# A change to a kernel

A Trainium2 kernel in raw Bass. Each change is traced through the code before it is run; then its result is given, and at the end why.

## The inputs

From the reference program:

~~~python
kernel_name = 'mk_macaron_d2_jaxref_r8_ec32c8'
~~~

The reference program's inputs, by name, type and shape:

~~~text
L0_attn_x: float32 [16, 256, 128]
L0_attn_Wq: float32 [128, 128]
L0_attn_Wk: float32 [128, 128]
L0_attn_Wv: float32 [128, 128]
L0_attn_Wbeta: float32 [16, 128]
L0_attn_bbeta: float32 [16]
L0_attn_Wmix: float32 [16, 128]
L0_attn_bmix: float32 [16]
L0_attn_Wgate: float32 [8, 128]
L0_attn_bgate: float32 [8]
L0_attn_Wout: float32 [128, 128]
L0_attn_bout: float32 [128]
L0_attn_ln_g: float32 [128]
L0_attn_ln_b: float32 [128]
L0_ffn_CB: float32 [128, 128]
L0_ffn_SCB: float32 [128]
L0_ffn_bias: float32 [128]
L1_attn_Wk: float32 [128, 128]
L1_attn_bk: float32 [128]
L1_attn_gk: float32 [128]
L1_attn_betak: float32 [128]
L1_attn_Wq: float32 [128, 128]
L1_attn_bq: float32 [128]
L1_attn_gq: float32 [128]
L1_attn_betaq: float32 [128]
L1_attn_Wv: float32 [128, 128]
L1_attn_bv: float32 [128]
L1_attn_gv: float32 [128]
L1_attn_betav: float32 [128]
L1_ffn_Wq: float32 [128, 128]
L1_ffn_bq: float32 [128]
L1_ffn_Wk: float32 [128, 128]
L1_ffn_bk: float32 [128]
L1_ffn_Wv: float32 [128, 128]
L1_ffn_bv: float32 [128]
L1_ffn_Wo: float32 [128, 128]
L1_ffn_bo: float32 [128]
L1_ffn_router_w: float32 [128, 1]
L1_ffn_router_b: float32 [1]
L1_ffn_W1: float32 [4, 128, 512]
L1_ffn_b1: float32 [4, 512]
L1_ffn_W2: float32 [4, 512, 128]
L1_ffn_b2: float32 [4, 128]
L1_ffn_ln1_g: float32 [128]
L1_ffn_ln1_b: float32 [128]
L1_ffn_ln2_g: float32 [128]
L1_ffn_ln2_b: float32 [128]
~~~

## The kernel

This version passes the check below. Parts that the changes do not touch are left out, as marked.

~~~python
from contextlib import ExitStack
import numpy as np
import concourse.bass as bass
from concourse import mybir
ALU = mybir.AluOpType
ACT = mybir.ActivationFunctionType
AX_X = mybir.AxisListType.X
F32 = mybir.dt.float32
BF16 = mybir.dt.bfloat16
I32 = mybir.dt.int32
P = 128
SEQS, T = 16, 256
TILES = SEQS * T // P
TP = 4
N = TP * P
PAIRS = TILES // TP
# ... lines 17 to 24 left out
PHASES = ("ffn", "linear", "ffn", "experts", "attn", "experts")
# ... lines 26 to 34 left out
PACK = {}
# ... lines 36 to 43 left out
def need(engine, sem, value):
    if not isinstance(value, int) or value > 0:
        engine.wait_ge(sem, value)
class Link:
    def __init__(self, engine, sem, index, per):
        self.engine, self.sem, self.start, self.per, self.k = engine, sem, index * per, per, 0
    def __call__(self, instruction):
        instruction.then_inc(self.sem, 1)
        self.k += 1
        need(self.engine, self.sem, self.start + self.k)
# ... lines 54 to 57 left out
def program(nc, x, pack, rows, w1, w2, out):
    with ExitStack() as ctx:
        def sb(name, shape, dt=F32, scope=ctx):
            return scope.enter_context(nc.sbuf_tensor(name, shape, dt))
        def sem(name):
            return ctx.enter_context(nc.semaphore(name))
# ... lines 64 to 66 left out
        X = sb("X", [P, TILES, P])
# ... lines 68 to 80 left out
        ve2 = sb("ve2", [P, TP])
        rs2 = sb("rs2", [P, TP])
# ... lines 83 to 97 left out
        with ExitStack() as early:
# ... lines 99 to 104 left out
            I1 = sb("I1", [P, 512], scope=early)
# ... lines 106 to 119 left out
            mx = sb("mx", [P, TP, H0], scope=early)
# ... lines 121 to 140 left out
            HG = sb("HG", [P, TP, P], scope=early)
# ... lines 142 to 174 left out
        EG = sb("EG", [P, TP, P])
# ... lines 176 to 186 left out
        setup_done = sem("setup_done")
# ... lines 188 to 194 stand in the diff
            rstd = sem("ffn_rstd")
# ... lines 196 to 244 left out
        class A:
# ... lines 246 to 279 left out
            mx = sem("heads_mx")
# ... lines 281 to 338 left out
        schedule, runs, xp = [], {}, 1
        for name in PHASES:
            schedule.append((name, runs.get(name, 0), xp))
            runs[name] = runs.get(name, 0) + 1
            xp += 1
        def token_stats(dve, src, st_, mv_, ve_, link, var_sem):
# ... lines 345 to 351 left out
            dve.tensor_scalar(ve_[:, :], mv_[:, :, 1], LN_EPS, None, ALU.add).then_inc(var_sem, 1)
        def token_norm(dve, src, dst, mv_, rs_):
# ... lines 354 to 368 stand in the diff
            for n in range(-1, first):
                step(n, n % 2, *stages(n))
# ... lines 371 to 389 stand in the diff
            sp.dma_start(W[:, :], pack).then_inc(w_loaded, 16)
            sp.dma_start(R[:, 0:2, :].rearrange("p r c -> p (r c)"),
                         rows[0:2 * P].partition_broadcast(P)).then_inc(w_loaded, 16)
            for n in range(PAIRS):
                sp.dma_start(X[:, TP * n:TP * n + TP, :],
                             x[N * n:N * n + N, :].rearrange("(t p) c -> p t c", p=P)).then_inc(x_loaded, 16)
            sp.dma_start(R[:, 2:, :].rearrange("p r c -> p (r c)"),
                         rows[2 * P:].partition_broadcast(P)).then_inc(rest_loaded, 16)
            for e in range(EXPERTS):
                sp.dma_start(W1[:, e, :], w1[e]).then_inc(rest_loaded, 16)
                sp.dma_start(W2[:, e, :, :], w2[e].rearrange("(k p) c -> p k c", p=P)).then_inc(rest_loaded, 16)
            def experts(run, xp):
                g8 = 8 * run
                def move_max(n, b, par):
                    written, loaded = (A.mwr0, A.mwr1)[b], (A.ml0, A.ml1)[b]
                    need(sp, (A.m0ev, A.m1ev)[b], n + (g8 + 1))
                    sp.dma_start(scr_m[b].rearrange("s h t -> h s t"), MH[b][:, :, :]).then_inc(written, 16)
                    need(sp, written, n * 16 + (16 * g8 + 16))
                    for a in range(2):
                        r = 64 * a + SLOTS * D1
                        sp.dma_start(QS[par][r:r + 2, b, :, :],
                                     scr_m[b].rearrange("s (g a) t -> a s g t", a=2)[a]).then_inc(loaded, 16)
                def load_parts(n, b, par):
                    for a in range(2):
                        for scr, dst in ((scr_q, QS), (scr_k, KS)):
# ... lines 415 to 421 stand in the diff
                    if pre:
                        need(sp, A.parts, n * 2 + (2 * g8 + 4))
                        need(sp, A.qkl0, n * 64 + 64 * (g8 + 1))
                        need(sp, A.qkl1, n * 64 + 64 * (g8 + 1))
                        for b in range(2):
                            h = slice(T * b, T * b + T)
                            for scr, pt, at, src in ((scr_q, PQ[0], 0, (0, 3)), (scr_q, PQ[0], 3, (0, 2)),
                                                     (scr_q, PQ[0], 5, (0, 1)), (scr_k, PQ[1], 0, (0, 0)),
                                                     (scr_k, PQ[1], 3, (1, 1)), (scr_k, PQ[1], 5, (2, 3))):
                                k = SLOTS - at if at == 5 else (3, 2)[at == 3]
                                if src[1] > src[0]:
                                    s = pt[:, src[0]:src[1], h]
                                else:
                                    s = over(pt[:, src[0]:src[0] + 1, h], [P, k, T])
                                sp.dma_start(scr[b, at:at + k].rearrange("s r t -> r s t"), s).then_inc(A.scr, 16)
                        need(sp, A.scr, n * 192 + 192 * (g8 + 2))
                        if att:
                            need(sp, A.s, n * 32 + (32 * g8 - 16))
                        load_parts(n + 1, 0, other)
                    if mx:
                        move_max(n, 0, par)
                    if pre:
                        if att:
                            need(sp, A.s, n * 32 + 32 * g8)
                        load_parts(n + 1, 1, other)
                if run == 0:
                    sp.wait_ge(A.ones, 1)
                    for b in range(2):
                        for a in range(2):
# ... lines 451 to 462 stand in the diff
        @block.gpsimd
        def _(pool):
# ... lines 465 to 467 left out
            def ffn(run, xp):
                def step(n, par, pre, mid, main):
# ... lines 470 to 482 stand in the diff
                        if post and i == 6:
                            power(L.var2, L.rstd2, n, ve2, rs2)
                        if post and i == 7:
                            need(pool, L.hn, n)
                            pool.tensor_tensor(HG[:, :, :], HN[:, :, :], row4("lng"), ALU.mult).then_inc(L.hg, 1)
                            need(pool, L.hg, n)
                            pool.tensor_tensor(HG[:, :, :], HG[:, :, :], row4("lnb"), ALU.add).then_inc(L.xd, 1)
                        if main:
                            j = n * 8 + i
                            need(pool, L.bcused, j * 3 + 2)
                            need(pool, L.scopied, j * 2 + 1)
                            need(pool, L.av, j - 1)
                            s = SS[i % 2][:, 256:512].rearrange("p (o t) -> p o t", o=1)
                            pool.tensor_tensor(A0[i % 2][:, 2:4, :],
                                               DD0[i % 2][:, 512:1024].rearrange("p (j t) -> p j t", j=2),
                                               over(s, [P, 2, T]), ALU.mult).then_inc(L.a1, 1)
                            need(pool, L.bcused, j * 3 + 3)
                            need(pool, L.scopied, j * 2 + 2)
                            s = SS[i % 2][:, 512:768].rearrange("p (h o t) -> p h o t", h=2, o=1)
# ... lines 502 to 517 stand in the diff
                        need(pool, A.vev, c + 1)
                        need(pool, A.pv, c * 32 - 32)
                        bv = over(row("bv").rearrange("p (o h d) -> p o h d", o=1, h=H1), [P, TP, H1, D1])
                        pool.tensor_tensor(V1[par][:, :, :, 0:D1],
                                           VS[:, :, :].rearrange("p t (h d) -> p t h d", h=H1), bv,
                                           ALU.add).then_inc(A.vcopied, 1)
                    if pre:
                        for h in range(2):
                            need(pool, A.hi, c * 2 + (3 + h))
                            pool.tensor_tensor(qkr[h][:, :], qk32[h][:, :], PQ[h][:, 0, :],
# ... lines 528 to 533 stand in the diff
                            pool.tensor_tensor(PQ[h][:, 2, :], qkr[h][:, :], PQ[h][:, 1, :],
                                               ALU.subtract).then_inc(A.parts, 1)
                    if post:
                        power(A.var2, A.rstd2, c - 1, ve2, rs2)
                    if fin:
                        need(pool, E.norm, c - 3)
                        pool.tensor_tensor(EG[:, :, :], EN[:, :, :], row4("ln2g"), ALU.mult).then_inc(E.g, 1)
                        need(pool, E.g, c - 3)
                        pool.tensor_tensor(EG[:, :, :], EG[:, :, :], row4("ln2b"), ALU.add).then_inc(E.b, 1)
                    if post:
                        need(pool, A.zn, c - 1)
                        pool.tensor_tensor(ZG[:, :, :], ZN[:, :, :], row4("ln1g"), ALU.mult).then_inc(A.zg, 1)
                        need(pool, A.zg, c - 1)
                        need(pool, E.acc, c * 4 - 15)
                        pool.tensor_tensor(XS[par][:, :, :], ZG[:, :, :], row4("ln1b"), ALU.add).then_inc(A.x1, 1)
                    if mx:
                        need(pool, A.norm, c + 1)
# ... lines 551 to 557 stand in the diff
                        pool.memset(V1[b][:, :, :, :], 0.0).then_inc(A.vzero, 1)
                    pool.wait_ge(A.vzero, 2)
# ... lines 560 to 566 stand in the diff
                    return over(R[:, k:k + 3, :].rearrange("p (o k) c -> p o (k c)", o=1), [P, TP, 3 * P])
                def step(n, par, pre, mid, main):
                    other = 1 - par
                    if pre:
                        power(V.var, V.rstd, n + 3, ve, rs)
                    if mid:
                        need(pool, V.norm12, n + 2)
                        w = KQV[other][:, :, :, :].rearrange("p t k c -> p t (k c)")
                        pool.tensor_tensor(w, w, rows3("agk"), ALU.mult).then_inc(V.g, 1)
# ... lines 576 to 588 stand in the diff
                pool.memset(VG[b][:, :, :, :], 0.0).then_inc(consts_done, 1)
# ... lines 590 to 594 left out
            run_phases(pool, {"ffn": ffn, "linear": linear, "experts": experts, "attn": attn})
        @block.scalar
        def _(act):
            def ffn(run, xp):
                def step(n, par, pre, mid, main):
# ... lines 600 to 609 stand in the diff
                            need(act, L.e0, n + 2)
                            act.activation(E1[:, :, :], E0[:, :, :], ACT.Exp).then_inc(L.e1, 1)
                        if (main, pre)[i == 7]:
# ... lines 613 to 619 left out
                        if (i == 0 and post) or (i == 4 and main):
# ... lines 621 to 646 left out
                        if pre and i == 6:
                            need(act, L.bT, n + 2)
                            bt = bank[7][:, :].rearrange("p (b t) -> p b t", b=2)
# ... lines 650 to 656 stand in the diff
# ... lines 657 to 659 left out
# ... lines 660 to 666 stand in the diff
# ... lines 667 to 672 left out
                    for i in range(SLOTS_H):
# ... lines 674 to 677 left out
                        if att:
# ... lines 679 to 696 left out
                        if kind == "W1" and (post, exp, fin)[lag - 2]:
                            relu(n - lag, e, k)
                        if (i == 1 and post) or (i in (9, 17, 25) and att):
                            copy_sums(i)
                        if pre and i == 16:
# ... lines 702 to 708 stand in the diff
                        need(act, V.turned, n + 3)
                        need(act, V.proj, n * 4 + 8)
                        act.activation(YVT[:, :], bank[0][:, :], ACT.Copy).then_inc(V.copied, 1)
                    if main:
                        for t in range(TP):
                            need(act, V.nmx, n * 2 + (1 + t // 2))
                            act.activation(PA[:, t, :], bank[5 + t // 2][:, (t % 2) * T:(t % 2) * T + T], ACT.Exp,
                                           bias=nmx[:, t:t + 1], accum_out=esum[:, t:t + 1]).then_inc(V.e, 1)
                        for u in range(2):
                            need(act, V.pT, n * 2 + (1 + u))
                            act.activation(PAT[u][:, :], bank[3 + u][:, :], ACT.Copy).then_inc(V.pc, 1)
                    if mid:
                        for h in range(2):
# ... lines 722 to 728 stand in the diff
        @block.tensor
        def _(pe):
            ident = wt("ident")
            def ffn(run, xp):
# ... lines 733 to 739 stand in the diff
                        last.then_inc(F.mm, 1)
                    if mid:
                        need(pe, F.norm, n + (8 * run + 2))
# ... lines 743 to 749 stand in the diff
# ... lines 750 to 779 left out
                def turn_sums(n, main, b):
                    for t in (2 * b, 2 * b + 1):
# ... lines 782 to 784 left out
                        elif main:
# ... lines 786 to 789 left out
                        for r in range(4):
# ... lines 791 to 797 stand in the diff
                        after = (n, i + 1, par) if i < 7 else (n + 1, 0, other)
                        after = after if (pre if i == 7 else main) else None
                        if post and i == 0:
                            turn_sums(n, main, 0)
                        if main:
                            decays(n, i, par, 2)
                        if after:
# ... lines 805 to 808 left out
                            scores(*after, 0)
                            decays(*after, 0)
# ... lines 811 to 851 left out
                        if pre and i == 6:
# ... lines 853 to 859 left out
                            for t in range(TP):
# ... lines 861 to 867 stand in the diff
# ... lines 868 to 902 left out
                def project(src, weight, done):
                    for t in range(TP):
# ... lines 905 to 911 stand in the diff
                        return n + (1 - lag + g8) if not isinstance(n, int) else min(max(n - lag + 1, 0), PAIRS) + g8
                    for i in range(SLOTS_H):
                        b, s = i // 16, i % 16
                        q = c * 32 + (i - 32)
                        if att:
# ... lines 917 to 926 left out
                        if mx:
# ... lines 928 to 936 left out
                            last.then_inc(A.mx, 1)
# ... lines 938 to 996 left out
                        if mx and i == 20:
# ... lines 998 to 1003 left out
                        if post and i == 26:
                            need(pe, A.m0ev, upto(0))
# ... lines 1006 to 1016 stand in the diff
                    if main:
                        need(pe, V.kqc, n * 2 + 2)
                        for t in range(TP):
                            last = pe.matmul(bank[5 + t // 2][:, (t % 2) * T:(t % 2) * T + T],
                                             kqT[0][:, t * P:(t + 1) * P],
                                             kqT[1][:, (t // 2) * T:(t // 2) * T + T], start=True, stop=True)
                            if t % 2:
                                last.then_inc(V.s, 1)
                    if pre:
                        need(pe, V.norm, n + 3)
                        for t in range(TP):
                            last = pe.transpose(bank[0][:, t * P:(t + 1) * P], YV[par][:, t, :], ident)
                        last.then_inc(V.turned, 1)
                        need(pe, V.copied, n + 3)
                        a0 = PACK["kqv"][0]
                        for t in range(TP):
                            need(pe, V.biased, n * 4 + (t + 7))
                            pe.matmul(bank[1 + t % 2][:, 0:3 * P], YVT[:, t * P:(t + 1) * P], W[:, a0:a0 + 3 * P],
                                      start=True, stop=True).then_inc(V.proj, 1)
                    if main:
                        need(pe, V.e, n * 4 + 4)
                        for u in range(2):
                            for t in range(TP):
                                last = pe.transpose(bank[3 + u][:, t * P:(t + 1) * P], PA[:, t, u * P:(u + 1) * P],
# ... lines 1041 to 1047 stand in the diff
                                                 KQV[par][:, 2 * (t // 2) + u, 2, :], start=(u == 0), stop=(u == 1))
                        last.then_inc(V.av, 1)
                    if mid:
                        need(pe, V.kqv, n + 2)
                        for h in range(2):
# ... lines 1053 to 1060 stand in the diff
        @block.vector
        def _(dve):
            def xs(n):
                return lambda t: X[:, bass.ds(n * TP + t, 1), :].rearrange("p o c -> p (o c)")
            def ffn(run, xp):
                def step(n, par, pre, mid, main):
                    if mid:
                        need(dve, F.rstd, n + (8 * run + 2))
# ... lines 1069 to 1075 stand in the diff
                    if main:
# ... lines 1077 to 1084 stand in the diff
                    for u in range(2):
                        need(dve, L.pt, n * 4 + (2 * b + u - 3))
                        last = dve.tensor_scalar(den[:, u, :], ps[u][:, :, D0], DEN_EPS, None, ALU.add)
# ... lines 1088 to 1096 left out
                    dve.tensor_tensor(YO[:, 2 * b:2 * b + 2, :].rearrange("p u (h e) -> p (u h) e", e=D0),
                                      pr[:, :, 0, :], pr[:, :, 1, :], ALU.add).then_inc(L.yo, 1)
                def scan(n, i, c):
# ... lines 1100 to 1105 left out
                    dve.tensor_tensor_scan(dst, bank[(3 * i + c) % 2][:, :], (I0 if c < 2 else I1)[:, :], 0.0,
                                           ALU.mult, ALU.add).then_inc(L.bcused, 1)
                def weigh(n, i):
# ... lines 1109 to 1111 left out
                    need(dve, L.av, j - 1)
# ... lines 1113 to 1119 stand in the diff
                        link_gate = Link(dve, L.link_gate, n + 1, 4)
                    if post:
# ... lines 1122 to 1128 stand in the diff
                            r = ROW["bmg"]
                            link_gate(dve.tensor_tensor(MG[:, :, :],
                                                        bank[7][:, 0:TP * 40].rearrange("p (t c) -> p t c", t=TP),
                                                        over(R[:, r:r + 1, 0:40], [P, TP, 40]), ALU.add))
                            mix = MG[:, :, 0:HJ].rearrange("p t (h j) -> p t h j", j=J0)
                            link_gate(dve.tensor_tensor(mx[:, :, :], mix[:, :, :, 0], mix[:, :, :, 1], ALU.max))
                            dve.tensor_tensor(E0[:, :, 0:HJ].rearrange("p t (h j) -> p t h j", j=J0), mix,
                                              over(mx[:, :, :].unsqueeze(3), [P, TP, H0, J0]), ALU.subtract)
                            dve.tensor_scalar(E0[:, :, HJ:40], MG[:, :, HJ:40], -1.0, None,
                                              ALU.mult).then_inc(L.e0, 1)
                        if main:
# ... lines 1140 to 1150 left out
                        if pre and i == 4:
                            need(dve, L.qx, n * 8 + 8)
                            need(dve, L.exp4, n * 4 + 6)
                            dve.scalar_tensor_tensor(out=qf[:, :], in0=ex[:, 0, :], scalar=1.0, in1=re[:, 0, :],
                                                     op0=ALU.min, op1=ALU.add).then_inc(L.qf, 1)
# ... lines 1156 to 1168 left out
                        if pre and i == 5:
                            need(dve, L.exp4, n * 4 + 8)
                            dve.scalar_tensor_tensor(out=kT[other][:, :], in0=ex[:, 1, :], scalar=1.0,
                                                     in1=re[:, 1, :], op0=ALU.min, op1=ALU.add).then_inc(L.qf, 1)
# ... lines 1173 to 1180 left out
                        if post and i == 5:
                            need(dve, L.wo, n)
                            need(dve, L.yr, n)
                            dve.tensor_tensor(HR[:, :, :], tiles(6), YR0[:, :, :], ALU.add).then_inc(L.hr, 1)
                            need(dve, L.hr, n)
                            token_stats(dve, lambda t: HR[:, t, :], st2, mv2, ve2, link_out, L.var2)
                        if post and i == 6:
                            need(dve, L.rstd2, n)
                            token_norm(dve, lambda t: HR[:, t, :], lambda t: HN[:, t, :], mv2, rs2).then_inc(L.hn, 1)
# ... lines 1190 to 1196 left out
                        if main and i == 7:
# ... lines 1198 to 1203 stand in the diff
                        link_post.close()
# ... lines 1205 to 1216 stand in the diff
                def split_max(c, b):
# ... lines 1218 to 1224 left out
                def take(n, e):
# ... lines 1226 to 1228 left out
                    dve.tensor_tensor(YB[:, :, :], tiles(7), row4(f"b2_{e}"), ALU.add).then_inc(E.yused, 1)
# ... lines 1230 to 1245 left out
                def moments(st_, mv_, ve_, link, var_sem):
# ... lines 1247 to 1250 left out
                    dve.tensor_scalar(ve_[:, :], mv_[:, :, 1], LN_EPS, None, ALU.add).then_inc(var_sem, 1)
# ... lines 1252 to 1256 left out
                def masks(n, par, acc):
# ... lines 1258 to 1262 left out
                    link(dve.tensor_reduce(key[0][:, :], KP[:, :, :], AX_X, ALU.add))
                    link(dve.tensor_scalar(key[0][:, :], key[0][:, :], row("rb")[:, 0:1], None, ALU.add))
# ... lines 1265 to 1271 left out
                    for e in range(EXPERTS):
# ... lines 1273 to 1279 stand in the diff
                        link_x = Link(dve, A.link_ln, c + 1, 2)
                    if post:
                        link_n, link_z = Link(dve, A.link_n, c - 2, 4), Link(dve, A.link_z, c - 2, 2)
                    if fin:
# ... lines 1284 to 1293 left out
                    for i in range(SLOTS_H):
                        b, s = i // 16, i % 16
                        if mx:
                            qt, a, g = s // 8, s % 2, s % 8 // 2 * 2
                            need(dve, A.mx, c * 32 + (i + 1))
                            h = 2 * g + a
                            dve.tensor_reduce(NM[:, 2 * b + qt, h:h + 3:2],
# ... lines 1301 to 1307 stand in the diff
                        if pre and i == 3:
# ... lines 1309 to 1311 left out
                        if pre and i == 9:
                            need(dve, A.q, c + 2)
                            need(dve, A.r1, c * 2 + 2)
                            dve.tensor_scalar(qk32[0][:, :], bank[6][:, :], wt("bq")[:, 0:1], SCALE, ALU.add,
                                              ALU.mult).then_inc(A.qev, 1)
                        if att and i == 2:
# ... lines 1318 to 1333 left out
                        if post and i == 14:
                            need(dve, A.wo, c - 1)
                            need(dve, A.yr, c - 1)
                            dve.tensor_tensor(Z[:, :, :], tiles(6), YR1[par][:, :, :], ALU.add).then_inc(A.z, 1)
# ... lines 1338 to 1347 left out
                        if post and i == 21:
                            scale(lambda t: Z[:, t, :], lambda t: ZN[:, t, :], mv2, rs2, (2, 3)).then_inc(A.zn, 1)
# ... lines 1350 to 1358 left out
                        if exp and i == 14:
                            take(n - 3, 0)
                        if fin and i == 15:
# ... lines 1362 to 1364 left out
                        if exp and i == 17:
                            gather(n - 3, other, 0)
                        if exp and i == 22:
                            take(n - 3, 1)
                        if exp and i == 23:
                            gather(n - 3, other, 1)
# ... lines 1371 to 1390 stand in the diff
                        need(dve, V.rstd12, n + 2)
# ... lines 1392 to 1399 left out
                    if main:
# ... lines 1401 to 1405 left out
                    if pre:
                        k = ROW["abk"]
                        need(dve, V.norm12, n + 2)
                        for t in range(TP):
                            need(dve, V.proj, n * 4 + (t + 9))
                            dve.tensor_tensor(RAW[:, t, :, :].rearrange("p k c -> p (k c)"), bank[1 + t % 2][:, 0:3 * P],
                                              R[:, k:k + 3, :].rearrange("p k c -> p (k c)"),
                                              ALU.add).then_inc(V.biased, 1)
# ... lines 1414 to 1419 left out
                        dve.tensor_tensor(mean12[:, :], st12[:, :, 1], st12[:, :, 4], ALU.add)
                        link(dve.tensor_tensor(var12[:, :], st12[:, :, 2], st12[:, :, 5], ALU.add))
                        dve.tensor_tensor(dif12[:, :], dif12[:, :], dif12[:, :], ALU.mult)
                        dve.tensor_scalar(mean12[:, :], mean12[:, :], 0.5, None, ALU.mult)
                        link(dve.tensor_scalar(var12[:, :], var12[:, :], 1.0 / P, LN_EPS, ALU.mult, ALU.add))
                        dve.scalar_tensor_tensor(out=ve12[:, :], in0=dif12[:, :], scalar=0.25, in1=var12[:, :],
                                                 op0=ALU.mult, op1=ALU.add).then_inc(V.var12, 1)
# ... lines 1427 to 1433 stand in the diff
                        need(dve, V.yx, n + 1)
                        for t in range(TP):
                            at = X[:, bass.ds(n * TP + t, 1), :].rearrange("p o c -> p (o c)")
# ... lines 1437 to 1444 stand in the diff
            link(dve.tensor_scalar(row("scb"), row("scb"), 0.5 / 127.0, None, ALU.mult))
            for t in (0, 2):
                dve.tensor_copy(I0[:, t * P:(t + 1) * P], wt("ident"))
            for t in range(TP):
                dve.tensor_copy(I1[:, t * P:(t + 1) * P], wt("ident"))
# ... lines 1450 to 1452 left out
            link(dve.tensor_tensor(rowsel[:, :], a, b, ALU.add))
            link(dve.tensor_tensor(rowsel[:, :], rowsel[:, :], c, ALU.add))
            link(dve.tensor_copy(SEL[:, :, :], over(rowsel[:, :].unsqueeze(2), [P, HJ, P])))
# ... lines 1456 to 1462 stand in the diff
    g = lambda k: np.asarray(a[k], dtype=f)
    pack = np.zeros((P, PACKED), f)
    def put(name, value):
        at, n = PACK[name]
        pack[:, at:at + n] = np.asarray(value).reshape(P, n)
# ... lines 1468 to 1513 left out
~~~

## The check

Each version is built for the chip and then run in the instruction-level simulator with its race detector on. The run must end, and the outputs must be finite and agree with the reference within bounds. A version can fail by a data race, a semaphore race, a deadlock, NaN or inf, wrong values, a read of memory that it has not written, or a refusal by the build. The simulator fills memory that was never written with NaN and refuses most reads of bytes that still belong to an earlier tile. The race detector takes semaphore waits and drains, with what follows from them, as order. Queue order serves between TensorE's matmuls and transposes, except in the row-tile case below; on another engine it does not order a compute instruction's write after an earlier compute instruction's read, whatever the distance. It also counts as data races, when nothing orders them, two engines on one PSUM bank and 32-partition quadrant, reads included; two matmuls from different row tiles of one tiling mode into one bank and quadrant; and two Pool instructions in which different Q7 cores both read or both write the same 16 partitions, the cores being counted from each operand's start partition. A wait on an engine's compute instruction covers its earlier compute instructions. Most reads of SBUF or PSUM bytes last written under another tensor's name are refused, padding included.

## Change 1, to the kernel above

~~~diff
--- before.py
+++ after.py
@@ -188,7 +188,9 @@
         setup_link = sem("setup_link")
         halved = sem("halved")
         consts_done = sem("consts_done")
-        x_done = sem("x_done")
+        x_even, x_odd = sem("x_even"), sem("x_odd")
+        x_of = [(x_even, x_odd)[k % 2] for k in range(len(PHASES) + 1)]
+        base = [(k + 1) // 2 * PAIRS for k in range(len(PHASES) + 1)]
         class F:
             link = sem("ffn_link")
             var = sem("ffn_var")
@@ -354,15 +356,18 @@
             for t in range(TP):
                 last = dve.tensor_scalar(dst(t), src(t), mv_[:, t, 0:1], rs_[:, t:t + 1], ALU.subtract, ALU.mult)
             return last
-        def linear_steps(engine, step):
+        LEADS = {"linear": {i: i - 2 for i in range(PAIRS - 1)}, "experts": {0: -2, 12: -1}}
+        def nothing(i):
+            pass
+        def linear_steps(engine, step, between):
             step(-1, 1, True, False, False)
             step(0, 0, True, True, False)
             with engine.Fori(0, PAIRS // 2 - 1) as it:
                 step(it * 2 + 1, 1, True, True, True)
                 step(it * 2 + 2, 0, True, True, True)
             step(PAIRS - 1, 1, False, True, True)
-            step(PAIRS, 0, False, False, True)
-        def experts_steps(engine, step):
+            step(PAIRS, 0, False, False, True, between)
+        def experts_steps(engine, step, between):
             def stages(n):
                 return [0 <= n - back < PAIRS for back in (-1, 0, 1, 2, 3, 4)]
             first, last = 4, PAIRS - 2
@@ -371,19 +376,39 @@
             with engine.Fori(0, (last - first) // 2) as it:
                 step(it * 2 + first, 0, *stages(first))
                 step(it * 2 + (first + 1), 1, *stages(first))
-            for n in range(last, PAIRS + 4):
+            for n in range(last, PAIRS + 3):
                 step(n, n % 2, *stages(n))
-        def short_steps(engine, step):
-            step(-2, 0, True, False, False)
-            step(-1, 1, True, True, False)
-            with engine.Fori(0, PAIRS // 2 - 1) as it:
-                step(it * 2, 0, True, True, True)
-                step(it * 2 + 1, 1, True, True, True)
-            step(PAIRS - 2, 0, False, True, True)
-            step(PAIRS - 1, 1, False, False, True)
+            step(PAIRS + 3, 1, *stages(PAIRS + 3), between)
+        def short_step(step, n):
+            step(n, n % 2, n + 2 < PAIRS, 0 <= n + 1 < PAIRS, 0 <= n)
+        def short_steps(engine, step, first):
+            for n in range(first, 0):
+                short_step(step, n)
+            if first <= 0:
+                with engine.Fori(0, PAIRS // 2 - 1) as it:
+                    step(it * 2, 0, True, True, True)
+                    step(it * 2 + 1, 1, True, True, True)
+            for n in range(first if first > 0 else PAIRS - 2, PAIRS):
+                short_step(step, n)
         def run_phases(engine, phases):
-            for name, run, xp in schedule:
-                phases[name](run, xp)
+            made, first = None, -2
+            for k, (name, run, xp) in enumerate(schedule):
+                step = made or phases[name](run, xp)
+                lead = LEADS.get(name, {}) if k + 1 < len(schedule) else {}
+                made = None
+                if lead:
+                    after, after_run, after_xp = schedule[k + 1]
+                    made = phases[after](after_run, after_xp)
+                def between(i):
+                    if i in lead:
+                        short_step(made, lead[i])
+                if name == "linear":
+                    linear_steps(engine, step, between)
+                elif name == "experts":
+                    experts_steps(engine, step, between)
+                else:
+                    short_steps(engine, step, first)
+                first = max(lead.values()) + 1 if lead else -2
         block = ctx.enter_context(nc.Block())
         @block.sync
         def _(sp):
@@ -415,7 +440,7 @@
                             sp.dma_start(dst[par][64 * a:64 * a + SLOTS * D1, b, :, :].rearrange("p g t -> p (g t)"),
                                          scr[b, :, 64 * a:64 * a + 64, :].rearrange("s (d g) t -> s d (g t)", d=D1)
                                          ).then_inc((A.qkl0, A.qkl1)[b], 16)
-                def step(n, par, pre, mx, att, post, exp, fin):
+                def step(n, par, pre, mx, att, post, exp, fin, between=nothing):
                     other = 1 - par
                     if att:
                         move_max(n - 1, 1, other)
@@ -451,12 +476,12 @@
                             r = 64 * a + SLOTS * D1
                             sp.dma_start(KS[b][r:r + 2, :, :, :].rearrange("p b g t -> p (b g t)"),
                                          ones[:, :]).then_inc(A.ready, 16)
-                experts_steps(sp, step)
+                experts_steps(sp, step, nothing)
             for name, run, xp in schedule:
                 if name == "experts":
                     experts(run, xp)
             with sp.Fori(0, PAIRS) as n:
-                sp.wait_ge(x_done, n + (8 * schedule[-1][2] + 1))
+                sp.wait_ge(x_of[-1], n + (base[-1] + 1))
                 sp.dma_start(out[bass.ds(n * N, N), :].rearrange("(t p) c -> p t c", p=P),
                              X[:, bass.ds(n * TP, TP), :]).then_inc(stored, 16)
             sp.wait_ge(stored, 16 * PAIRS)
@@ -470,13 +495,13 @@
                     if pre:
                         power(F.var, F.rstd, n + (8 * run + 3), ve, rs)
                     if mid:
-                        need(pool, x_done, n + (8 * xp - 6))
-                        need(pool, x_done, n + 8 * xp)
+                        need(pool, x_of[xp - 1], n + (base[xp - 1] + 2))
+                        need(pool, x_of[xp], n + base[xp])
                         pool.tensor_tensor(XB[1 - par][:, :, :], X[:, bass.ds((n + 1) * TP, TP), :], row4("qbias"),
                                            ALU.add).then_inc(F.xb, 1)
-                short_steps(pool, step)
+                return step
             def linear(run, xp):
-                def step(n, par, pre, main, post):
+                def step(n, par, pre, main, post, between=nothing):
                     if pre:
                         power(L.var, L.rstd, n + 2, ve, rs)
                     for i in range(8):
@@ -502,16 +527,18 @@
                             pool.tensor_tensor(A1[i % 2][:, :, :].rearrange("p (h j) t -> p h j t", h=2),
                                                DD1[i % 2][:, :].rearrange("p (h j t) -> p h j t", h=2, j=2),
                                                over(s, [P, 2, 2, P]), ALU.mult).then_inc(L.a1, 1)
+                        between(i)
                     if main:
                         need(pool, L.norm, n + 1)
                         need(pool, L.hr, n)
                         pool.tensor_tensor(YR0[:, :, :], Y0[par][:, :, :], row4("bout"), ALU.add).then_inc(L.yr, 1)
                 pool.wait_ge(rest_loaded, 16 * REST)
-                linear_steps(pool, step)
+                return step
             def experts(run, xp):
                 g8 = 8 * run
-                def step(n, par, pre, mx, att, post, exp, fin):
+                def step(n, par, pre, mx, att, post, exp, fin, between=nothing):
                     c = n + g8
+                    between(0)
                     if pre:
                         power(A.var, A.rstd, c + 2, ve, rs)
                     if mx:
@@ -528,6 +555,7 @@
                                                ALU.subtract).then_inc(A.r1, 1)
                     if fin:
                         power(E.var, E.rstd, c - 3, ve3, rs3)
+                    between(12)
                     if pre:
                         for h in range(2):
                             need(pool, A.mid, c * 2 + (3 + h))
@@ -551,7 +579,7 @@
                         need(pool, A.z, c - 1)
                         pool.tensor_tensor(YR1[par][:, :, :], Y1[par][:, :, :], row4("bo"), ALU.add).then_inc(A.yr, 1)
                 if run == 0:
-                    need(pool, x_done, 8 * xp)
+                    need(pool, x_of[xp - 1], base[xp - 1] + PAIRS)
                     pool.wait_ge(halved, 1)
                     pool.memset(ones[:, :], 1.0).then_inc(A.ones, 1)
                     for b in range(2):
@@ -560,7 +588,7 @@
                     for b in range(2):
                         pool.memset(V1[b][:, :, :, D1:D1 + 1], 1.0).then_inc(A.vzero, 1)
                     pool.wait_ge(A.vzero, 4)
-                experts_steps(pool, step)
+                return step
             def attn(run, xp):
                 def rows3(name):
                     k = ROW[name]
@@ -576,13 +604,13 @@
                         need(pool, V.g, n + 2)
                         pool.tensor_tensor(w, w, rows3("aek"), ALU.add).then_inc(V.kqv, 1)
                         need(pool, V.norm, n + 2)
-                        need(pool, x_done, n + 8 * xp)
+                        need(pool, x_of[xp], n + base[xp])
                         pool.tensor_tensor(YX[other][:, :, :], YV[other][:, :, :], X[:, bass.ds((n + 1) * TP, TP), :],
                                            ALU.add).then_inc(V.yx, 1)
                     if pre:
                         need(pool, V.var12, n + 3)
                         pool.tensor_tensor(rs12[:, :], ve12[:, :], half12[:, :], ALU.pow).then_inc(V.rstd12, 1)
-                short_steps(pool, step)
+                return step
             pool.memset(half12[:, :], -0.5).then_inc(consts_done, 1)
             pool.memset(half[:, :], -0.5).then_inc(consts_done, 1)
             for b in range(2):
@@ -600,10 +628,10 @@
                     if mid:
                         need(act, F.turned, n + (8 * run + 2))
                         act.activation(FYT[1 - par][:, :], bank[1 - par][:, :], ACT.Copy).then_inc(F.copied, 1)
-                short_steps(act, step)
+                return step
             def linear(run, xp):
                 hmask = wt("hmask")
-                def step(n, par, pre, main, post):
+                def step(n, par, pre, main, post, between=nothing):
                     other = 1 - par
                     for i in range(8):
                         if pre and i == 4:
@@ -650,7 +678,8 @@
                             act.activation(STK[other][:, :, 1:T], bt[:, :, 1:T], ACT.Copy).then_inc(L.stk, 1)
                             act.activation(STK[other][:, :, T + 1:T + P], bt[:, :, P + 1:T],
                                            ACT.Copy).then_inc(L.stk, 1)
-                linear_steps(act, step)
+                        between(i)
+                return step
             def experts(run, xp):
                 g8 = 8 * run
                 def relu(p, e, k):
@@ -660,7 +689,7 @@
                     b0 = PACK["b1"][0] + CH * e + k
                     act.activation(HB[e % 2][:, k, :], bank[5][:, :], ACT.Relu,
                                    bias=W[:, b0:b0 + 1]).then_inc(E.relu, 1)
-                def step(n, par, pre, mx, att, post, exp, fin):
+                def step(n, par, pre, mx, att, post, exp, fin, between=nothing):
                     c = n + g8
                     def copy_sums(i):
                         h, back = {9: (0, 2), 17: (1, 2), 25: (2, 2), 1: (3, 3)}[i]
@@ -702,7 +731,8 @@
                             need(act, A.v, c + 2)
                             need(act, A.vcopied, c + 1)
                             act.activation(VS[:, :, :], tiles(6), ACT.Copy).then_inc(A.vev, 1)
-                experts_steps(act, step)
+                        between(i)
+                return step
             def attn(run, xp):
                 def step(n, par, pre, mid, main):
                     if pre:
@@ -722,7 +752,7 @@
                             need(act, V.kqT, n * 2 + (3 + h))
                             need(act, V.s, n * 2 + 2)
                             act.activation(kqT[h][:, :], bank[3 + h][:, :], ACT.Copy).then_inc(V.kqc, 1)
-                short_steps(act, step)
+                return step
             act.wait_ge(w_loaded, 32)
             act.wait_ge(setup_done, 1)
             run_phases(act, {"ffn": ffn, "linear": linear, "experts": experts, "attn": attn})
@@ -733,7 +763,7 @@
                 def step(n, par, pre, mid, main):
                     if main:
                         need(pe, F.copied, n + (8 * run + 1))
-                        need(pe, x_done, n + (8 * xp - 1))
+                        need(pe, x_of[xp], n + (base[xp] - 1))
                         for t in range(TP):
                             last = pe.matmul(bank[2 + par][:, t * P:(t + 1) * P], FYT[par][:, t * P:(t + 1) * P],
                                              wt("cbt"), start=True, stop=True)
@@ -743,7 +773,7 @@
                         for t in range(TP):
                             last = pe.transpose(bank[1 - par][:, t * P:(t + 1) * P], FY[1 - par][:, t, :], ident)
                         last.then_inc(F.turned, 1)
-                short_steps(pe, step)
+                return step
             def linear(run, xp):
                 vm0 = PACK["vmg"][0]
                 def sums(j, seq, par, s):
@@ -791,7 +821,7 @@
                             last = pe.transpose(bank[6 + t % 2][:, r * P:(r + 1) * P],
                                                 OT0[b][:, r, (t % 2) * P:(t % 2) * P + P], ident)
                         last.then_inc(L.pt, 1)
-                def step(n, par, pre, main, post):
+                def step(n, par, pre, main, post, between=nothing):
                     other = 1 - par
                     for i in range(8):
                         j = n * 8 + i
@@ -861,7 +891,8 @@
                                 last = pe.matmul(bank[6][:, t * P:(t + 1) * P], YT0[:, t * P:(t + 1) * P],
                                                  W[:, vm0:vm0 + P], start=True, stop=True)
                             last.then_inc(L.vmg, 1)
-                linear_steps(pe, step)
+                        between(i)
+                return step
             def experts(run, xp):
                 g8 = 8 * run
                 def unit(p, kind, e, k):
@@ -905,7 +936,7 @@
                         last = pe.matmul(bank[6][:, t * P:(t + 1) * P], src[:, t * P:(t + 1) * P], weight,
                                          start=True, stop=True)
                     last.then_inc(done, 1)
-                def step(n, par, pre, mx, att, post, exp, fin):
+                def step(n, par, pre, mx, att, post, exp, fin, between=nothing):
                     c = n + g8
                     other = 1 - par
                     def upto(lag):
@@ -1006,11 +1037,12 @@
                             need(pe, A.z, c - 1)
                             need(pe, A.x1, c - 1)
                             turn(XS[par], E.turned)
-                need(pe, x_done, 8 * xp)
+                        between(i)
+                need(pe, x_of[xp - 1], base[xp - 1] + PAIRS)
                 if run == 0:
                     pe.wait_ge(A.ready, 64)
                     pe.wait_ge(rest_loaded, 16 * REST)
-                experts_steps(pe, step)
+                return step
             def attn(run, xp):
                 def step(n, par, pre, mid, main):
                     other = 1 - par
@@ -1041,7 +1073,7 @@
                                                     ident)
                             last.then_inc(V.pT, 1)
                         need(pe, V.pc, n * 2 + 2)
-                        need(pe, x_done, n + 8 * xp)
+                        need(pe, x_of[xp], n + base[xp])
                         for t in range(TP):
                             for u in range(2):
                                 last = pe.matmul(bank[7][:, t * P:(t + 1) * P], PAT[u][:, t * P:(t + 1) * P],
@@ -1053,8 +1085,7 @@
                             for t in range(TP):
                                 last = pe.transpose(bank[3 + h][:, t * P:(t + 1) * P], KQV[other][:, t, h, :], ident)
                             last.then_inc(V.kqT, 1)
-                need(pe, x_done, 8 * xp)
-                short_steps(pe, step)
+                return step
             pe.wait_ge(w_loaded, 32)
             pe.wait_ge(setup_done, 1)
             run_phases(pe, {"ffn": ffn, "linear": linear, "experts": experts, "attn": attn})
@@ -1069,7 +1100,7 @@
                         token_norm(dve, xs(n + 1), lambda t: FY[1 - par][:, t, :], mv, rs).then_inc(F.norm, 1)
                     if pre:
                         link = Link(dve, F.link, n + (8 * run + 2), 2)
-                        need(dve, x_done, n + (8 * xp - 5))
+                        need(dve, x_of[xp - 1], n + (base[xp - 1] + 3))
                         need(dve, F.norm, n + (8 * run + 2))
                         token_stats(dve, xs(n + 2), st, mv, ve, link, F.var)
                         link.close()
@@ -1077,8 +1108,8 @@
                         need(dve, F.mm, n + (8 * run + 1))
                         need(dve, F.xb, n + (8 * run + 1))
                         dve.tensor_tensor(X[:, bass.ds(n * TP, TP), :], tiles(2 + par), XB[par][:, :, :],
-                                          ALU.add).then_inc(x_done, 1)
-                short_steps(dve, step)
+                                          ALU.add).then_inc(x_of[xp], 1)
+                return step
             def linear(run, xp):
                 def finish_tiles(link, n, b, other):
                     ps = [bank[6 + u][:, :].rearrange("p (h e) -> p h e", e=32) for u in range(2)]
@@ -1113,7 +1144,7 @@
                     s = SS[i % 2][:, 0:256].rearrange("p (o t) -> p o t", o=1)
                     dve.tensor_tensor(A0[i % 2][:, 0:2, :], DD0[i % 2][:, 0:512].rearrange("p (j t) -> p j t", j=2),
                                       over(s, [P, 2, T]), ALU.mult).then_inc(L.a0, 1)
-                def step(n, par, pre, main, post):
+                def step(n, par, pre, main, post, between=nothing):
                     other = 1 - par
                     if pre:
                         link_ln, link_beta = Link(dve, L.link_ln, n + 1, 2), Link(dve, L.link_beta, n + 1, 7)
@@ -1122,7 +1153,7 @@
                         link_post, link_out = Link(dve, L.link_post, n - 1, 6), Link(dve, L.link_out, n - 1, 2)
                     for i in range(8):
                         if pre and i == 0:
-                            need(dve, x_done, n + (8 * xp - 6))
+                            need(dve, x_of[xp - 1], n + (base[xp - 1] + 2))
                             token_stats(dve, xs(n + 1), st, mv, ve, link_ln, L.var)
                         if pre and i == 4:
                             need(dve, L.mg, n + 2)
@@ -1198,6 +1229,7 @@
                             scan(n, i, 2)
                         if post and i == 1:
                             finish_tiles(link_post, n, 1, other)
+                        between(i)
                     if pre:
                         link_ln.close()
                     if post:
@@ -1205,12 +1237,12 @@
                         link_out.close()
                         need(dve, L.xd, n)
                         at = bass.ds((n - 1) * TP, TP)
-                        dve.tensor_tensor(X[:, at, :], X[:, at, :], HG[:, :, :], ALU.add).then_inc(x_done, 1)
+                        dve.tensor_tensor(X[:, at, :], X[:, at, :], HG[:, :, :], ALU.add).then_inc(x_of[xp], 1)
                 dve.wait_ge(rest_loaded, 16 * REST)
                 for name in ("ln2g", "ln2b"):
                     last = dve.tensor_scalar(row(name), row(name), 0.5, None, ALU.mult)
                 last.then_inc(halved, 1)
-                linear_steps(dve, step)
+                return step
             def experts(run, xp):
                 g8 = 8 * run
                 SCALE = float(D1) ** -0.5
@@ -1273,7 +1305,7 @@
                         last = dve.tensor_scalar(MK[par][:, e, :], key[2][:, :], float(e), None, ALU.is_equal)
                     last.then_inc(E.mask, 1)
                     link.close()
-                def step(n, par, pre, mx, att, post, exp, fin):
+                def step(n, par, pre, mx, att, post, exp, fin, between=nothing):
                     c = n + g8
                     other = 1 - par
                     if pre:
@@ -1301,7 +1333,7 @@
                                               bank[2 + i % 2][:, :].rearrange("p (u t) -> p u t", u=2), AX_X,
                                               ALU.max, negate=True).then_inc(A.red, 1)
                         if pre and i == 0:
-                            need(dve, x_done, n + (8 * xp - 6))
+                            need(dve, x_of[xp - 1], n + (base[xp - 1] + 2))
                             stats(xs(n + 1), st, link_x)
                         if pre and i == 1:
                             moments(st, mv, ve, link_x, A.var)
@@ -1371,20 +1403,21 @@
                         if fin and i == 25:
                             need(dve, E.b, c - 3)
                             at = bass.ds((n - 4) * TP, TP)
-                            dve.tensor_tensor(X[:, at, :], X[:, at, :], EG[:, :, :], ALU.add).then_inc(x_done, 1)
+                            dve.tensor_tensor(X[:, at, :], X[:, at, :], EG[:, :, :], ALU.add).then_inc(x_of[xp], 1)
                         if post and i == 27:
                             masks(n - 2, par, (c - 2) * 4 - 2)
                         if exp and i == 30:
                             take(n - 3, 2)
                         if exp and i == 31:
                             gather(n - 3, other, 2)
-                experts_steps(dve, step)
+                        between(i)
+                return step
             def attn(run, xp):
                 def step(n, par, pre, mid, main):
                     other = 1 - par
                     if pre:
                         link = Link(dve, V.link_ln, n + 2, 2)
-                        need(dve, x_done, n + (8 * xp - 5))
+                        need(dve, x_of[xp - 1], n + (base[xp - 1] + 3))
                         token_stats(dve, xs(n + 2), st, mv, ve, link, V.var)
                         link.close()
                     if mid:
@@ -1427,7 +1460,7 @@
                         link.close()
                     if main:
                         need(dve, V.e, n * 4 + 4)
-                        need(dve, x_done, n + 8 * xp)
+                        need(dve, x_of[xp], n + base[xp])
                         dve.reciprocal(rsum[:, :], esum[:, :]).then_inc(V.sumr, 1)
                         need(dve, V.sumr, n + 1)
                         need(dve, V.av, n + 1)
@@ -1437,8 +1470,8 @@
                             last = dve.scalar_tensor_tensor(out=at, in0=bank[7][:, t * P:(t + 1) * P],
                                                             scalar=rsum[:, t:t + 1], in1=YX[par][:, t, :],
                                                             op0=ALU.mult, op1=ALU.add)
-                        last.then_inc(x_done, 1)
-                short_steps(dve, step)
+                        last.then_inc(x_of[xp], 1)
+                return step
             dve.wait_ge(w_loaded, 32)
             link = Link(dve, setup_link, 0, 4)
             dve.memset(I0[:, :], 0.0)
@@ -1456,7 +1489,8 @@
             link.close()
             dve.tensor_copy(rs[:, :], I1[:, 0:TP]).then_inc(setup_done, 1)
             dve.wait_ge(x_loaded, 16 * PAIRS)
-            dve.tensor_copy(rs2[:, :], I1[:, 0:TP]).then_inc(x_done, 8)
+            dve.tensor_copy(rs2[:, :], I1[:, 0:TP]).then_inc(x_of[0], PAIRS)
+            dve.tensor_copy(ve2[:, :], I1[:, 0:TP]).then_inc(x_of[1], PAIRS)
             run_phases(dve, {"ffn": ffn, "linear": linear, "experts": experts, "attn": attn})
 def _lay_out(a):
     f = np.float32
~~~

### Trace

1. Hunks in order.
- `x_done` becomes `x_even`/`x_odd`, with `x_of[k]` and `base[k]`.
- `LEADS` and `nothing` are new. `linear_steps`/`experts_steps` pass `between` to the last step only. `short_step`, `short_steps(first)` and `run_phases` place steps of the next phase inside that last step.
- SP: `experts_steps(sp, step, nothing)`, and the output wait moves to `x_of[-1]`.
- Pool, ACT, PE, DVE: every phase function returns `step`; `between(i)` ends each slot (Pool experts: `between(0)` and `between(12)`); x waits are renamed.
- PE attn loses `need(pe, x_done, 8 * xp)`.
- DVE start: `rs2` copy adds PAIRS to `x_of[0]`; a new `ve2` copy adds PAIRS to `x_of[1]`.

2. Counters. TILES = 32, TP = 4, PAIRS = 8. `base` is 0, 8, 8, 16, 16, 24, 24 for k = 0..6. x_even receives 8 at the start, then 8 each in phases 2, 4, 6, giving 16, 24, 32. x_odd receives 8 at the start, then phases 1, 3, 5 give 16, 24, 32. Phase k therefore starts from `base[k]` and ends at `base[k]+8` for k ≥ 1, and the input stands at 8 = base[0]+8. The last output wait is 7+25 = 32 on x_even, equal to its final value. The experts preambles wait 24 (k=3) and 32 (k=5) on x_odd, both reached. No wait exceeds its supply.

3. Can a mixed phase satisfy another's wait? Linear (xp=2) increments x_even while the leading ffn (xp=3) increments x_odd. Experts (xp=4) uses x_even and attn (xp=5) x_odd. All increments come from DVE in one program order, and the older readers of x_odd in linear ask at most 6+10 = 16, already met when ffn starts on it. The two-semaphore split closes this.

4. Call plumbing. `step(PAIRS, 0, False, False, True, between)` matches `(n, par, pre, main, post, between)`. `step(PAIRS + 3, 1, *stages(...), between)` gives six booleans and then the callback, and 11 % 2 = 1. `short_step` at -2 gives pre only; at -1 pre and mid; at 6 mid and main; at 7 main only; identical to the removed calls. After linear `first` = 5, so steps 5, 6, 7 remain. After experts `first` = 0, so the Fori runs 0..5 and then 6, 7. The last experts has no successor, so `lead` is empty. Linear's preamble still runs at k=1, because ffn has no LEADS entry; the functions made early (ffn, attn) hold no preamble instructions in the printed lines.

5. Does the lead reach an unwritten X pair? In linear's step 8, pairs 0..6 are done and x_even = 15. ffn n=4 (slot 6) reads pair 6 with wait `n + (base + 3)` = 15: met. Pair 7 is added after the slots, and n=5 waits 16 afterwards. Experts step 11 finishes pair 7 at slot 25, while attn leads read pairs 0 and 1 with waits 17 and 18; attn n=5 waits 24. No circle through X.

6. Buffers in the linear lead. ffn takes `st, mv, ve, rs`; linear touches these only under `pre`, last at n=6. Its post uses `st2, mv2, ve2, rs2`. DVE's wait on its own `L.hr` in step 7 covers the earlier reads by DVE, and `L.rstd` covers Pool's read of `ve`. `XB[1-par]` is rewritten after `x_of[xp]` ≥ n+16, meaning main n-1 has read its turn. X pair n is overwritten after `F.xb`. These are closed by waits rather than distance.

7. Banks in the linear lead. The first ffn transpose writes bank 0 after `F.norm`, a DVE instruction issued after all the scans that read banks 0 and 1; a wait on it covers them. Bank 2 is first written at n=0 (slot 2), after `F.copied`, which covers ACT's earlier copies. Printed post work on DVE reads 6 and 7 (`finish_tiles`, `tiles(6)`), while ffn reads 2 and 3. The bank used by some hidden ACT copies is in omitted lines and is not guessed.

8. Waiting circle in linear? Pool: ffn -2..3, then `power(L.var2...)` at slot 6, ffn 4, then HG. DVE: slot 5 emits `L.var2`, ffn 3, slot 6 waits `L.rstd2`, ffn 4, then waits `L.xd`. Pool's ffn 3 needs `F.var` from DVE's ffn 3, which precedes DVE's slot-6 wait, so Pool reaches the power. Pool's HG needs `L.hn`, issued before DVE's ffn 4; Pool's ffn 4 needs DVE ffn 4's `F.var`, also before DVE's `L.xd` wait. PE ffn at slot i needs `F.norm` from DVE's slot i, so PE work for DVE slot 5 (`L.wo`) must stand at slot 5 or earlier; its slot is omitted.

9. Experts lead. Pool: attn -2, E power, attn -1, then EG. DVE's attn -1 needs the second `V.rstd`, behind Pool's `need` on `E.var`; so DVE must issue `E.var` by slot 12. The printed `fin and i == 15` body is omitted, as is the place of `E.var`. Pool's EG work for `E.b` (slot 25) follows attn -1 and waits `E.norm`; nothing in attn -1 waits on it. The placement of `between(12)` directly after the E power in Pool is consistent with `E.var` before slot 12, but printed lines do not prove it.

10. Removed PE wait in attn: which bank reads did it guard? Bank 0 is written after `V.norm`; mid writes 3 and 4 after `V.kqv`. Main writes 5 and 6 after `V.kqc`: PE itself consumes every relu of bank 5 for the W2 matmuls, and waits `E.xt` for bank 6. Bank 7 is written after `V.e`, which follows DVE's `V.nmx` of step 0, issued after the whole experts phase on DVE. So DVE's last `take` from bank 7 is covered. The experts in step 11 have only `fin`; `copy_sums`, `split_max` and scores need att, mx or post, so banks 0..4 are free of printed users.

11. Attn statistics share `st, mv, ve, rs` with experts' `pre`, last at n=6; fin uses `ve3, rs3`. Whether attn's tensors share storage with experts' is in omitted allocations; the only printed nested scope is `early`, closed before `EG`.

12. New `ve2` copy: `I1` was written before the closed link; `ve2` is [P, TP], fully written. The later DVE write of `ve2` follows Link waits on later DVE instructions, which cover it.

13. Weighing: no printed fault is found. The riskiest new access is PE writing attn banks without the phase barrier, closed by `need(pe, V.e, n * 4 + 4)` and `need(pe, V.norm, n + 3)`. The remaining risk is a deadlock from omitted slot positions (`E.var`, `L.wo`), ahead of a race in omitted banks. The forecast is a pass.

Verdict before the run: it passes the check (chance of passing: 75 in 100).

### Result

The version passed the check.

## Why change 1 passed

A near version failed with a data race:

~~~text
RaceCondition: Single-core race (core 0)
WRITE(rs2) without proper synchronization with prior op WRITE(rs2) which is DVE instruction #15, but this WRITE is only synchronized with DVE instructions through #13.
Prior Instruction I-14647 : DVE TensorCopy out=[dt.float32@rs2_set:[[4, 128], [1, 4]]] in=[dt.float32@I1_set:[[512, 128], [1, 4]]]  update:S[x_even]+=8
Current Instruction I-14648 : DVE TensorCopy out=[dt.float32@rs2_set:[[4, 128], [1, 4]]] in=[dt.float32@I1_set:[[512, 128], [1, 4]]]  update:S[x_odd]+=8
~~~

From that version to this one:

~~~diff
--- before.py
+++ after.py
@@ -389,5 +389,5 @@
                     step(it * 2, 0, True, True, True)
                     step(it * 2 + 1, 1, True, True, True)
-            for n in range(max(first, PAIRS - 2), PAIRS):
+            for n in range(first if first > 0 else PAIRS - 2, PAIRS):
                 short_step(step, n)
         def run_phases(engine, phases):
@@ -539,4 +539,5 @@
                 def step(n, par, pre, mx, att, post, exp, fin, between=nothing):
                     c = n + g8
+                    between(0)
                     if pre:
                         power(A.var, A.rstd, c + 2, ve, rs)
@@ -555,4 +556,5 @@
                     if fin:
                         power(E.var, E.rstd, c - 3, ve3, rs3)
+                    between(12)
                     if pre:
                         for h in range(2):
@@ -562,5 +564,4 @@
                     if post:
                         power(A.var2, A.rstd2, c - 1, ve2, rs2)
-                    between(0)
                     if fin:
                         need(pool, E.norm, c - 3)
@@ -568,5 +569,4 @@
                         need(pool, E.g, c - 3)
                         pool.tensor_tensor(EG[:, :, :], EG[:, :, :], row4("ln2b"), ALU.add).then_inc(E.b, 1)
-                    between(12)
                     if post:
                         need(pool, A.zn, c - 1)
@@ -1491,5 +1491,5 @@
             dve.wait_ge(x_loaded, 16 * PAIRS)
             dve.tensor_copy(rs2[:, :], I1[:, 0:TP]).then_inc(x_of[0], PAIRS)
-            dve.tensor_copy(rs2[:, :], I1[:, 0:TP]).then_inc(x_of[1], PAIRS)
+            dve.tensor_copy(ve2[:, :], I1[:, 0:TP]).then_inc(x_of[1], PAIRS)
             run_phases(dve, {"ffn": ffn, "linear": linear, "experts": experts, "attn": attn})
 def _lay_out(a):
~~~

The near version broke at the start of the vector queue, where the split into two semaphores needs two carriers. `dve.tensor_copy(rs2[:, :], I1[:, 0:TP]).then_inc(x_of[0], PAIRS)` is followed directly by `dve.tensor_copy(ve2[:, :], I1[:, 0:TP]).then_inc(x_of[1], PAIRS)`. The outputs differ and both only read `I1`, so the pair needs no order.

In the near version the second copy also wrote `rs2`. The other hunks between the two versions are not what the message reports. Among them, after linear `first` is 5, so `max(first, PAIRS - 2)` would have left out ffn step 5. The message names that pair exactly: I-14647 adds 8 to `x_even`, I-14648 adds 8 to `x_odd`, and the second is synchronised only through DVE instruction #13 while the first is #15. The deciding rule comes from the message: queue order on this engine does not order one write after another, so a wait or a drain is required.

The new `ve2` write stays safe. The next printed writer on this queue is `dve.tensor_scalar(ve_[:, :], mv_[:, :, 1], LN_EPS, None, ALU.add)` inside `token_stats`, and in linear that call follows `need(dve, L.hr, n)`, a wait on a later instruction of the same queue. The 8 on each semaphore matches `base`, and the final output wait, 7 + 25 = 32, is reached. No run on a chip is shown.

The trace in hindsight. Step 12 decided the point the near version failed on: the target of the added copy. It covers `I1`, the size of `ve2` and its next writer, but does not say that a second write to `rs2` would have raced. Steps 2 and 3 close the counters; base 0, 8, 8, 16, 16, 24, 24 and the totals of 32 recount correctly. 

Steps 7, 8, 9 and 11 leave doubts on omitted lines: hidden bank users, the slot of `L.wo`, the slot of `E.var`, and shared storage. The pass settles these for the simulator only. Step 10 does not list attn's writes to banks 1 and 2 by `bank[1 + t % 2]`, though its last sentence counts those banks as free of printed users.

To carry over. When one counting semaphore is split and a copy is added only to carry the second initial increment, check that its output is not the bytes written by the copy just before it on the same vector queue with no wait between.
